# A change to a kernel

A Trainium2 kernel in raw Bass. Each change is traced through the code before it is run; then its result is given, and at the end why.

## The inputs

The reference program's inputs, by name, type and shape:

~~~text
x: float32 [4, 1024, 256]
ctx_2048: float32 [4, 77, 512]
mask_BxS2_ik0: int32 [4, 77]
L0_attn_Wq: float32 [256, 256]
L0_attn_bq: float32 [256]
L0_attn_Wk: float32 [256, 256]
L0_attn_bk: float32 [256]
L0_attn_Wv: float32 [256, 256]
L0_attn_bv: float32 [256]
L0_attn_Wo: float32 [256, 256]
L0_attn_bo: float32 [256]
L0_attn_ln_g: float32 [256]
L0_attn_ln_b: float32 [256]
L0_xattn_b: float32 [1]
L0_ffn_router_w: float32 [256, 8]
L0_ffn_up_w: float32 [8, 256, 1024]
L0_ffn_down_w: float32 [8, 1024, 256]
~~~

## The kernel

This version passes the check below. Parts that the changes do not touch are left out, as marked.

~~~python
from contextlib import ExitStack
import concourse.bass as bass
from concourse import mybir
F32 = mybir.dt.float32
F16 = mybir.dt.float16
BF16 = mybir.dt.bfloat16
I32 = mybir.dt.int32
ALU = mybir.AluOpType
ACT = mybir.ActivationFunctionType
AX_X = mybir.AxisListType.X
SUM = bass.bass_isa.ReduceOp.add
P = 128
B, N, C = 4, 1024, 256
CC = C // P
TB = N // P
NT = B * TB
LH, LD = 16, 16
HPC = P // LD
XH, XD = 8, 32
XPC = P // XD
KEYS = 77
CTX = 2 * C
EXP, TOPK, HID = 8, 4, 1024
HC = HID // P
SLOTS = 256
SB = SLOTS // P
ETILES = (TOPK * B * N + EXP * (SLOTS - 1)) // SLOTS
EBLOCKS = ETILES * SB
PAIRS = HC // 2
TRASH = SB * P
ROWS = B * N + TRASH
FLAT = XH * KEYS
FCH = -(-FLAT // P)
ROW = 2 * C + 2 * EXP
LN_EPS = 1e-5
MASKED = -1e30
XSCALE = 64.0
WTARGET = 2.0 ** 14
HTARGET = 2.0 ** 10
PARTS = 4
LOGIT0 = 1024 - 512 - XPC * KEYS
CONST_STEPS = 18 + 3 * FCH
PIECES = 4
EXPONENT = 0x7F800000
TRANS_SETUP = 4 * CC
# ... lines 46 to 53 stand in the diff
SPAN_MAX = max(b - a for a, b in SPAN)
# ... lines 55 to 68 stand in the diff
TILE_T = numbered(0, [("qkv", i) for i in range(TB)] + [u for u in UNITS if u[0] != "values"])
SMALL = numbered(2 * CC + 2, [u for u in UNITS if u[0] != "logits"])
def layer_kernel(nc, x, ctx, mask, Wq, bq, Wk, bk, Wv, bv, Wo, bo, ln_g, ln_b, xb, router, up, down, out):
    rows = nc.dram_tensor("token_rows", [ROWS, ROW // 2], F32, kind="Internal").ap()
    acc = nc.dram_tensor("token_sums", [ROWS, C], F32, kind="Internal").ap()
    with ExitStack() as all_:
        def keep(name, shape, dt):
            return all_.enter_context(nc.sbuf_tensor(name, shape, dt))
        k = {
            "wu": keep("w_up", [P, EXP, 2, CC, HID], F16),
            "wd": keep("w_down", [P, EXP, 2, HC, C], F16),
            "wpow": keep("w_pow", [P, 2 * EXP], F32),
            "rank": keep("rank", [P, EXP, NT], F32),
            "ident": keep("ident", [P, P], F32),
            "ones": keep("ones", [P, P], F32),
            "nhalf": keep("nhalf", [P, TB], F32),
        }
        attention(nc, k, rows, acc, x, ctx, mask, Wq, bq, Wk, bk, Wv, bv, Wo, bo, ln_g, ln_b, xb, router, up, down)
        with ExitStack() as plan:
            def tab(name, shape, dt):
                return plan.enter_context(nc.sbuf_tensor(name, shape, dt))
            k["slot_row"] = tab("slot_row", [P, EBLOCKS], I32)
            k["tile_expert"] = tab("tile_expert", [P, ETILES], I32)
# ... lines 92 to 98 left out
def attention(nc, k, rows, acc, x, ctx, mask, Wq, bq, Wk, bk, Wv, bv, Wo, bo, ln_g, ln_b, xb, router, up, down):
    st = ExitStack()
    with st:
# ... lines 102 to 109 left out
        Q = sb("Q", [P, TB, C])
        KZ = sb("KZ", [P, TB * (ROW // 2)])
        V = sb("V", [P, TB, CC, P + 1])
        K = KZ[:, 0:TB * C].rearrange("p (t c) -> p t c", c=C)
# ... lines 114 to 125 left out
        vx = sb("vx", [P, FCH, SPAN_MAX, XD + 1])
# ... lines 127 to 130 left out
        pr = sb("pr", [P, 2, XH, KEYS])
# ... lines 132 to 151 left out
        cmpa = sb("cmpa", [P, HT, EXP, EXP], BF16)
        cmpb = sb("cmpb", [P, HT, EXP, EXP], BF16)
# ... lines 154 to 168 left out
        zero32 = K[:, 2, :]
# ... lines 170 to 186 left out
        z_ready, x1_ready = sem("z_ready"), sem("x1_ready")
        lg_ready, xm_ready, xmb_ready, s_ready, p_ready = sem("lg_ready"), sem("xm_ready"), sem("xmb_ready"), sem("s_ready"), sem("p_ready")
        xr8_ready, r2_ready, x2_ready = sem("xr8_ready"), sem("r2_ready"), sem("x2_ready")
# ... lines 190 to 193 left out
        passed = {e: sem(f"passed_{i}") for i, e in enumerate((nc.gpsimd, nc.scalar, nc.vector, nc.sync))}
        x_in = x.rearrange("b (t p) c -> b p t c", p=P)
        rows_out = rows[0:B * N, :].rearrange("(b t p) r -> b p t r", p=P, t=TB)
        acc_out = acc[0:B * N, :].rearrange("(b t p) c -> b p t c", p=P, t=TB)
# ... lines 198 to 204 left out
        def trans_count(b, stage, i):
            return TRANS_SETUP + TRANS_BATCH * b + TRANS[stage, i] + 1
        def small_count(b, stage, i):
            return SMALL_SETUP + SMALL_BATCH * b + SMALL[stage, i] + 1
        block = st.enter_context(nc.Block())
        @block.sync
        def _(sp):
            for w, mat in enumerate((Wq, Wk, Wv, Wo)):
                sp.dma_start(w_nat[:, w, :, :], mat.rearrange("(o p) c -> p o c", p=P)).then_inc(setup_loaded, 16)
            for w, vec in enumerate((bq, bk, bv)):
# ... lines 215 to 219 left out
            sp.dma_start(rw[:, :, :], router.rearrange("(c p) e -> p c e", p=P)).then_inc(setup_loaded2, 16)
# ... lines 221 to 223 left out
            def load_values(of_batch):
                for c, p, h, key, n in SEGMENTS:
                    sp.dma_start(vx[p:p + n, c, h - SPAN[c][0], 0:XD], of_batch[key:key + n, C + h * XD:C + (h + 1) * XD]).then_inc(vx_loaded, 16)
# ... lines 227 to 229 left out
            for j in range(SB):
                sp.dma_start(rows[B * N + j * P:B * N + (j + 1) * P, :], zero16).then_inc(rows_stored[j], 16)
                sp.dma_start(acc[B * N + j * P:B * N + (j + 1) * P, :], zero32).then_inc(acc_stored[j], 16)
            sp.wait_ge(trans_ready, TRANS_SETUP)
            sp.dma_start(X[:, :, :], x_in[0]).then_inc(x_loaded, 16)
            def next_piece(b, q):
                sp.wait_ge(w_split, PARTS * (PIECES * b + (q + 1)))
                lone(sp)
                e, src = 2 * b + (q + 1) // 2, (up_in, down_in)[(q + 1) % 2]
                piece = one(src, e) if not isinstance(e, int) else src[e]
                sp.dma_start(W8[:, :].rearrange("p (c h) -> p c h", c=piece.shape[1]), piece).then_inc(w_loaded, 16)
            def store_x2(b, half):
                sp.wait_ge(x2_ready, TB * b + HT * (half + 1))
                lone(sp)
                at = slice(HT * half, HT * (half + 1))
                dst = acc_out[b] if isinstance(b, int) else one(acc_out, b)
                sp.dma_start(dst[:, at, :], Q[:, at, :]).then_inc(acc_stored[half], 16)
            def store_rows(b, half):
                sp.wait_ge(hi_ready, TB * b + HT * (half + 1))
                lone(sp)
                sp.wait_ge(lo_ready, TB * b + HT * (half + 1))
                lone(sp)
                sp.wait_ge(gates_ready, HALVES * b + half + 1)
                lone(sp)
                at = slice(HT * half, HT * (half + 1))
                dst = rows_out[b] if isinstance(b, int) else one(rows_out, b)
                sp.dma_start(dst[:, at, :], KZ[:, :].rearrange("p (t r) -> p t r", t=TB)[:, at, :]).then_inc(rows_stored[half], 16)
            with sp.Fori(0, B - 1) as b:
                next_piece(b, 0)
                next_piece(b, 1)
                next_piece(b, 2)
                sp.wait_ge(small_free, small_count(b, "proj", TB - 1))
                lone(sp)
                sp.dma_start(X[:, :, :], one(x_in, b + 1)).then_inc(x_loaded, 16)
                sp.dma_start(ctx_sb[:, :], one(ctx, b + 1)[:, 0:C]).then_inc(ctx_loaded, 16)
                sp.wait_ge(mask_ready, b + 1)
                lone(sp)
                sp.dma_start(mint[:, :], mask[bass.ds(b + 1, 1), :]).then_inc(mask_loaded, 16)
                store_x2(b, 0)
                store_rows(b, 0)
                store_x2(b, 1)
                load_values(one(ctx, b + 1))
                next_piece(b, 3)
                store_rows(b, 1)
            next_piece(B - 1, 0)
            next_piece(B - 1, 1)
            store_x2(B - 1, 0)
            store_rows(B - 1, 0)
            next_piece(B - 1, 2)
            store_x2(B - 1, 1)
            store_rows(B - 1, 1)
            for half in range(HALVES):
                sp.wait_ge(acc_stored[half], 16 * (B + 1))
                sp.wait_ge(rows_stored[half], 16 * (B + 1))
        @block.gpsimd
        def _(pool):
            steps = [0]
            def done(ins):
                steps[0] += 1
                ins.then_inc(consts, 1)
                pool.wait_ge(consts, steps[0])
            done(pool.memset(ident[:, :], 0.0))
            done(pool.affine_select(out=ident[:, :], in_=ident[:, :], compare_op=ALU.not_equal, fill=1.0,
                                    base=0, pattern=[[-1, P]], channel_multiplier=1))
            done(pool.memset(ones[:, :], 1.0))
            pool.memset(zero16, 0.0).then_inc(zeros_ready, 1)
            pool.memset(zero32, 0.0).then_inc(zeros_ready, 1)
            done(pool.memset(nhalf[:, :], -0.5))
            done(pool.memset(phalf[:, :], 0.5))
            done(pool.memset(one16[:, :], 1.0))
            done(pool.memset(V[:, :, :, P:P + 1], 1.0))
            done(pool.memset(vx[:, :, :, :], 0.0))
            for c, (h0, h1) in enumerate(SPAN):
                col = vx[:, c, 0:h1 - h0, XD]
                done(pool.memset(col, 1.0))
                done(pool.affine_select(out=col, in_=col, compare_op=ALU.is_ge, fill=0.0, base=c * P - h0 * KEYS,
# ... lines 306 to 308 left out
            for tile, heads, d in ((hsel, XPC, XD), (bsel, HPC, LD)):
# ... lines 310 to 333 left out
                                   at[:, 0, part * n:(part + 1) * n], ALU.subtract).then_inc(w_split, 1)
            def inverse_deviation(b, kind, i):
                pool.wait_ge(mv_ready[kind], TB * b + i + 1)
                lone(pool)
                pool.tensor_scalar(ve[:, kind, i:i + 1], mv[:, kind, i, 1:2], LN_EPS, None, ALU.add).then_inc(ve_ready[kind], 1)
                pool.wait_ge(ve_ready[kind], TB * b + i + 1)
                pool.tensor_tensor(rstd[:, kind, i:i + 1], ve[:, kind, i:i + 1], nhalf[:, 0:1], ALU.pow).then_inc(rstd_ready[kind], 1)
            with pool.Fori(0, B) as b:
                pool.wait_ge(mask_loaded, 16 * b + 16)
                lone(pool)
                pool.tensor_scalar(mrow[:, :], mint[:, :], -1.0, 1.0, ALU.mult, ALU.add).then_inc(pool_step, 1)
                pool.wait_ge(pool_step, 1 + b)
                lone(pool)
                for h in range(XPC):
                    ins = pool.tensor_scalar(mbf[:, h, :], mrow[:, :], MASKED, None, ALU.mult)
                ins.then_inc(mask_ready, 1)
                for i in range(TB):
                    if i == 0:
                        pool.wait_ge(small_free, SMALL_SETUP)
                    pool.wait_ge(trans_ready, trans_count(b, "qkv", i))
                    pool.tensor_tensor(X[:, i, :], X[:, i, :], cvec[:, :], ALU.add).then_inc(xc_ready, 1)
                    if i == FIRST_AT:
                        piece_norm(b, 0)
# ... lines 357 to 368 stand in the diff
                        inverse_deviation(b, 2, i)
                    for q in range(1, PIECES):
                        if step == SQUARE_AT[q]:
                            piece_norm(b, q)
                        if step - SPLIT_AT[q] in (0, 1):
                            for part in range(2):
                                split_low(b, q, 2 * (step - SPLIT_AT[q]) + part)
        @block.scalar
        def _(act):
            for w in range(4):
                for o in range(CC):
                    use = w * CC + o
                    act.wait_ge(trans_ready, use + 1)
                    dst = wqkv[:, :, w * C + o * P:w * C + (o + 1) * P] if w < 3 else woT[:, :, o * P:(o + 1) * P]
                    act.activation(dst, trans[use % 2][:, 0:CC, :], ACT.Copy).then_inc(trans_copied, 1)
            def copy_tile(b, stage, i, scale=1.0):
                act.wait_ge(trans_ready, trans_count(b, stage, i))
                act.activation(tT[:, TILE_T[stage, i] % 2, :, :], trans[TRANS[stage, i] % 2][:, 0:CC, :], ACT.Copy, scale=scale).then_inc(trans_copied, 1)
            def copy_probs(b, part, i):
                act.wait_ge(trans_ready, trans_count(b, part, i))
                rows_, at, n = (P, 0, 4) if part == "values" else (FLAT - 4 * P, 4, 1)
                act.activation(pT[0:rows_, i % 2, at:at + n, :], trans[TRANS[part, i] % 2][0:rows_, 0:n, :], ACT.Copy).then_inc(trans_copied, 1)
            def high_place(b, q):
# ... lines 392 to 400 left out
                    act.wait_ge(wsc_ready, PIECES * b + (q + 1))
                lone(act)
                act.activation(high_place(b, q)[:, at], W8[:, at], ACT.Copy, scale=wsc[:, 0:1])
                act.activation(W8[:, at], W8[:, at], ACT.Copy, scale=wsc[:, 0:1]).then_inc(whi_ready, 1)
            def shares(b, half):
                act.wait_ge(le_shift, HALVES * b + half + 1)
                at = slice(HT * half, HT * (half + 1))
                act.activation(le[:, at, :], le[:, at, :], ACT.Exp).then_inc(le_ready, 1)
            with act.Fori(0, B) as b:
                for i in range(TB + 2):
                    if i < TB:
                        copy_tile(b, "qkv", i)
                    if i >= 2:
                        act.wait_ge(qs_ready, TB * b + i - 1)
                        act.activation(Q[:, i - 2, :], Q[:, i - 2, :], ACT.Exp).then_inc(qe_ready, 1)
                    if i == FIRST_AT:
                        square_sum(b, 0)
                    if i - (FIRST_AT + 3) in range(PARTS):
                        split_high(b, 0, i - (FIRST_AT + 3))
                for g in range(2):
                    if g == 0:
                        act.wait_ge(ks_ready, b + 1)
                    else:
# ... lines 424 to 450 stand in the diff
                        if step - SPLIT_AT[q] in (0, 1):
                            split_high(b, q, 2 * (step - SPLIT_AT[q]) + 1)
                shares(b, 1)
        @block.vector
        def _(dve):
            def small_wait(b, s):
                dve.wait_ge(small_ready, SMALL_SETUP + SMALL_BATCH * b + s + 1)
                return small[(SMALL_SETUP + s) % 2]
            dve.wait_ge(setup_loaded2, 16 * 8)
            dve.wait_ge(consts, CONST_STEPS)
            for c in range(CC):
                dve.tensor_scalar(kdiag[:, c, :], ones[:, :], gb[:, 1, c:c + 1], None, ALU.mult).then_inc(lnbb_ready, 1)
            for c in range(CC):
                dve.wait_ge(small_ready, c + 1)
                dve.tensor_tensor(cvec[:, c * P:(c + 1) * P], small[c][:, 0:P], cvec[:, c * P:(c + 1) * P], ALU.add).then_inc(small_free, 1)
            for c in range(CC):
                dve.tensor_scalar(woT[:, c, :], woT[:, c, :], gb[:, 0, c:c + 1], None, ALU.mult).then_inc(woT_ready, 1)
            def scale(b, q):
                n = PIECES * b + q
                at = k["wpow"][:, bass.ds(n, 1)]
                dve.wait_ge(wnorm_ready, n + 1)
                dve.tensor_scalar(wcl[:, :], wnorm[:, :], 1e-18, None, ALU.max).then_inc(wstep, 1)
                dve.wait_ge(wstep, 3 * n + 1)
# ... lines 474 to 479 left out
            def stats(b, kind, i, src):
                n = TB * b + i
                dve.bn_stats(stat[:, kind, i % 2, :], src).then_inc(stat_ready[kind], 1)
                dve.wait_ge(stat_ready[kind], n + 1)
                lone(dve)
                dve.bn_aggr(mv[:, kind, i, :], stat[:, kind, i % 2, :]).then_inc(mv_ready[kind], 1)
            def norm(b, kind, i, tile, ready):
                dve.wait_ge(rstd_ready[kind], TB * b + i + 1)
                dve.tensor_scalar(tile, tile, mv[:, kind, i, 0:1], rstd[:, kind, i:i + 1], ALU.subtract, ALU.mult).then_inc(ready, 1)
            def take_out(b, i):
                n = TB * b + i
                o = small_wait(b, SMALL["out", i])[:, 0:CC * (P + HPC)].rearrange("p (c m) -> p c m", c=CC)
                rd = rden[:, i % 2, :].rearrange("p (c h) -> p c h", c=CC)
                dve.reciprocal(rd, o[:, :, P:P + HPC]).then_inc(rden_ready, 1)
                dve.wait_ge(rden_ready, n + 1)
                dve.tensor_tensor(K[:, i, :].rearrange("p (c h d) -> p c h d", c=CC, h=HPC),
                                  o[:, :, 0:P].rearrange("p c (h d) -> p c h d", h=HPC),
                                  rd.unsqueeze(3).to_broadcast([P, CC, HPC, LD]), ALU.mult).then_inc(small_free, 1)
                dve.wait_ge(small_free, small_count(b, "out", i))
                stats(b, 0, i, K[:, i, :])
            def take_proj(b, i):
                n = TB * b + i
                y = small_wait(b, SMALL["proj", i])
                dve.wait_ge(xc_ready, n + 1)
                dve.tensor_tensor(V[:, i, :, 0:P], y[:, 0:C].rearrange("p (c d) -> p c d", c=CC),
                                  X[:, i, :].rearrange("p (c d) -> p c d", c=CC), ALU.add).then_inc(small_free, 1)
                dve.wait_ge(small_free, small_count(b, "proj", i))
                stats(b, 1, i, V[:, i, :, 0:P])
            def take_logits(b, i):
                n = TB * b + i
                lg = big[i % 2][:, LOGIT0:LOGIT0 + XH * KEYS].rearrange("p (h k) -> p h k", h=XH)
                dve.wait_ge(lg_ready, n + 1)
                dve.tensor_reduce(xm[:, i % 2, :], lg, AX_X, ALU.max).then_inc(xm_ready, 1)
                dve.wait_ge(xm_ready, n + 1)
                dve.tensor_scalar(xmb[:, i % 2, :], xm[:, i % 2, :], bcol[:, 0:1], None, ALU.add).then_inc(xmb_ready, 1)
                dve.wait_ge(xmb_ready, n + 1)
                dve.scalar_tensor_tensor(out=pr[:, i % 2, :, :], in0=lg, scalar=bcol[:, 0:1],
                                         in1=xmb[:, i % 2, :].unsqueeze(2).to_broadcast([P, XH, KEYS]),
                                         op0=ALU.add, op1=ALU.subtract).then_inc(s_ready, 1)
            def take_values(b, i):
                n = TB * b + i
                o = small_wait(b, SMALL["values", i])[:, 0:XH * (XD + 1)].rearrange("p (h m) -> p h m", h=XH)
                dve.reciprocal(xr8[:, i % 2, :].unsqueeze(2), o[:, :, XD:XD + 1]).then_inc(xr8_ready, 1)
                dve.wait_ge(xr8_ready, n + 1)
                dve.tensor_tensor(Q[:, i, :].rearrange("p (h d) -> p h d", h=XH), o[:, :, 0:XD],
                                  xr8[:, i % 2, :].unsqueeze(2).to_broadcast([P, XH, XD]), ALU.mult).then_inc(small_free, 1)
            def take_router(b, i):
                dve.wait_ge(hi_ready, TB * b + i + 1)
                dve.scalar_tensor_tensor(out=XR[:, i, C:2 * C], in0=Q[:, i, :], scalar=XSCALE, in1=XR[:, i, 0:C],
                                         op0=ALU.mult, op1=ALU.subtract).then_inc(lo_ready, 1)
                lg8 = small_wait(b, SMALL["router", i])
                dve.tensor_copy(L[:, i, :], lg8[:, 0:EXP]).then_inc(small_free, 1)
            def choose(b, half):
                at = slice(HT * half, HT * (half + 1))
                dve.wait_ge(small_free, small_count(b, "router", HT * (half + 1) - 1))
                Lh, lmh = L[:, at, :], lm[:, at]
                lj = Lh.unsqueeze(2).to_broadcast([P, HT, EXP, EXP])
                le_ = Lh.unsqueeze(3).to_broadcast([P, HT, EXP, EXP])
# ... lines 538 to 542 left out
                dve.tensor_tensor(le[:, at, :], Lh, lmh.unsqueeze(2).to_broadcast([P, HT, EXP]), ALU.subtract).then_inc(le_shift, 1)
                dve.wait_ge(route_step, r0 + 3)
                dve.tensor_tensor(cmpb[:, :, :, :], cmpb[:, :, :, :], lower[:, :, :].unsqueeze(1).to_broadcast([P, HT, EXP, EXP]), ALU.mult).then_inc(route_step, 1)
# ... lines 546 to 550 left out
                dve.tensor_copy(k["rank"][:, :, bass.ds(TB * b + HT * half, HT)].rearrange("p e t -> p t e"), rk[:, at, :])
            def gates(b, half):
                at = slice(HT * half, HT * (half + 1))
# ... lines 554 to 562 left out
                dve.tensor_tensor(XR[:, at, 2 * C:ROW].bitcast(F32), le[:, at, :],
                                  gsum[:, 1, at].unsqueeze(2).to_broadcast([P, HT, EXP]), ALU.mult).then_inc(gates_ready, 1)
# ... lines 565 to 567 left out
            with dve.Fori(0, B) as b:
# ... lines 569 to 572 left out
                for i in range(TB):
                    n = TB * b + i
                    if i % HT == 0:
                        dve.wait_ge(rows_stored[i // HT], 16 * (b + 1))
                        dve.wait_ge(acc_stored[i // HT], 16 * (b + 1))
                    src = big[i % 2]
                    dve.wait_ge(qkv_ready, n + 1)
                    dve.tensor_tensor(Q[:, i, :], src[:, 0:C], bias[:, 0:C], ALU.add).then_inc(qk_ready, 1)
                    dve.tensor_tensor(K[:, i, :], src[:, C:2 * C], bias[:, C:2 * C], ALU.add).then_inc(qk_ready, 1)
                    dve.tensor_tensor(V[:, i, :, 0:P], src[:, 2 * C:3 * C].rearrange("p (c d) -> p c d", c=CC),
                                      bias[:, 2 * C:3 * C].rearrange("p (c d) -> p c d", c=CC), ALU.add).then_inc(v_ready, 1)
                    q3 = Q[:, i, :].rearrange("p (h d) -> p h d", h=LH)
                    dve.wait_ge(qk_ready, 2 * n + 2)
                    dve.tensor_reduce(qm[:, i % 2, :], q3, AX_X, ALU.max).then_inc(qm_ready, 1)
                    if i == 0:
                        dve.tensor_copy(kmx[:, :], K[:, 0, :]).then_inc(kmx_ready, 1)
                    else:
                        dve.wait_ge(kmx_ready, n)
                        dve.tensor_tensor(kmx[:, :], kmx[:, :], K[:, i, :], ALU.max).then_inc(kmx_ready, 1)
                    dve.wait_ge(qm_ready, n + 1)
                    dve.tensor_tensor(q3, q3, qm[:, i % 2, :].unsqueeze(2).to_broadcast([P, LH, LD]), ALU.subtract).then_inc(qs_ready, 1)
                    if i == FIRST_AT + 2:
                        scale(b, 0)
                km = small_wait(b, CC)
                dve.tensor_reduce(km2[:, :], km[:, 0:C].rearrange("p (c t) -> p c t", c=CC), AX_X, ALU.max).then_inc(small_free, 1)
                dve.wait_ge(small_free, SMALL_SETUP + SMALL_BATCH * b + CC + 1)
                for c in range(CC):
                    dve.tensor_scalar(kdiag[:, c, :], ident[:, :], km2[:, c:c + 1], None, ALU.mult).then_inc(kdiag_ready, 1)
                kb = small_wait(b, CC + 1)
                for g in range(2):
                    dve.tensor_tensor(K[:, 4 * g:4 * g + 4, :], K[:, 4 * g:4 * g + 4, :],
                                      kb[:, 0:C].unsqueeze(1).to_broadcast([P, 4, C]), ALU.subtract
                                      ).then_inc((ks_ready, small_free)[g], 1)
                for c in range(CC):
                    sp_ = small_wait(b, CC + 2 + c)
                    dve.reciprocal(rst[:, c:c + 1], sp_[:, P:P + 1]).then_inc(rst_ready, 1)
                    dve.wait_ge(rst_ready, CC * b + c + 1)
                    dve.scalar_tensor_tensor(out=state[:, c, 0:P].rearrange("p (h d) -> p h d", h=HPC),
                                             in0=sp_[:, 0:P].rearrange("p (h d) -> p h d", h=HPC), scalar=rst[:, c:c + 1],
# ... lines 612 to 642 stand in the diff
        @block.tensor
        def _(pe):
            pe.wait_ge(consts, CONST_STEPS)
            pe.wait_ge(setup_loaded, 16 * 4)
            for w in range(4):
                for o in range(CC):
                    use = w * CC + o
                    if use >= 2:
                        pe.wait_ge(trans_copied, use - 1)
                    for c in range(CC):
                        ins = pe.transpose(trans[use % 2][:, c, :], w_nat[:, w, o, c * P:(c + 1) * P], ident[:, :])
                    ins.then_inc(trans_ready, 1)
            pe.wait_ge(trans_copied, TRANS_SETUP)
            pe.wait_ge(lnbb_ready, CC)
            for half in range(CC):
                for c in range(CC):
                    ins = pe.matmul(small[half][:, 0:P], kdiag[:, c, :], woT[:, c, half * P:(half + 1) * P],
                                    start=(c == 0), stop=(c == CC - 1))
                ins.then_inc(small_ready, 1)
            with pe.Fori(0, B) as b:
                def turn_tile(stage, i, src):
                    pe.wait_ge(trans_copied, trans_count(b, stage, i) - 2)
                    for c in range(CC):
                        ins = pe.transpose(trans[TRANS[stage, i] % 2][:, c, :], src(c), ident[:, :])
                    ins.then_inc(trans_ready, 1)
                def turned(stage, i):
                    pe.wait_ge(trans_copied, trans_count(b, stage, i))
                    return tT[:, TILE_T[stage, i] % 2, :, :]
# ... lines 671 to 673 left out
                def turn(stage, i):
                    if stage == "out":
                        pe.wait_ge(qe_ready, TB * b + i + 1)
                        turn_tile(stage, i, lambda c: Q[:, i, c * P:(c + 1) * P])
                    elif stage == "proj":
                        pe.wait_ge(z_ready, TB * b + i + 1)
                        turn_tile(stage, i, lambda c: K[:, i, c * P:(c + 1) * P])
                    elif stage == "logits":
                        pe.wait_ge(x1_ready, TB * b + i + 1)
                        turn_tile(stage, i, lambda c: V[:, i, c, 0:P])
                    elif stage == "router":
                        pe.wait_ge(x2_ready, TB * b + i + 1)
                        turn_tile(stage, i, lambda c: Q[:, i, c * P:(c + 1) * P])
                    else:
                        pe.wait_ge(p_ready, TB * b + i + 1)
                        flat = pr[:, i % 2, :, :].rearrange("p h k -> p (h k)")
                        for part, chunks in (("values", range(4)), ("values2", range(4, FCH))):
                            pe.wait_ge(trans_copied, trans_count(b, part, i) - 2)
                            for c in chunks:
                                n = min(P, FLAT - c * P)
                                ins = pe.transpose(trans[TRANS[part, i] % 2][0:n, c % 4, :], flat[:, c * P:c * P + n], ident[:, :])
                            ins.then_inc(trans_ready, 1)
                def multiply(stage, i):
                    if stage == "out":
                        qT = turned(stage, i)
                        if i == 0:
                            pe.wait_ge(small_free, SMALL_SETUP + SMALL_BATCH * b + 2 * CC + 2)
                        dst = small_slot(SMALL[stage, i])
                        for c in range(CC):
                            ins = pe.matmul(dst[:, c * (P + HPC):(c + 1) * (P + HPC)], qT[:, c, :], state[:, c, :], start=True, stop=True)
                        ins.then_inc(small_ready, 1)
                    elif stage == "proj":
                        zT = turned(stage, i)
                        if i == 0:
                            pe.wait_ge(woT_ready, CC)
                        dst = small_slot(SMALL[stage, i])
                        for c in range(CC):
                            ins = pe.matmul(dst[:, 0:C], zT[:, c, :], woT[:, c, :], start=(c == 0), stop=(c == CC - 1))
                        ins.then_inc(small_ready, 1)
                    elif stage == "logits":
                        x1T = turned(stage, i)
                        if i == 0:
                            pe.wait_ge(mask_ready, b + 1)
                        if i >= 2:
                            pe.wait_ge(s_ready, TB * b + i - 1)
                        for c in range(CC):
                            dst = big[i % 2][:, LOGIT0 + c * XPC * KEYS:LOGIT0 + (c + 1) * XPC * KEYS]
                            pe.matmul(dst, x1T[:, c, :], kbd[:, c, :, :].rearrange("p h k -> p (h k)"), start=True, stop=False)
                            ins = pe.matmul(dst, one16[:, :], mbf[:, :, :].rearrange("p h k -> p (h k)"), start=False, stop=True)
                        ins.then_inc(lg_ready, 1)
                    elif stage == "values":
                        if i == 0:
                            pe.wait_ge(vx_loaded, 16 * len(SEGMENTS) * (b + 1))
                        pe.wait_ge(trans_copied, trans_count(b, "values2", i))
                        dst = small_slot(SMALL[stage, i])
                        for c, (h0, h1) in enumerate(SPAN):
                            n = min(P, FLAT - c * P)
                            ins = pe.matmul(dst[:, h0 * (XD + 1):h1 * (XD + 1)], pT[0:n, i % 2, c, :],
                                            vx[0:n, c, 0:h1 - h0, :].rearrange("p h d -> p (h d)"),
                                            start=(c == 0), stop=(c == FCH - 1), skip_group_check=True)
                        ins.then_inc(small_ready, 1)
                    else:
                        x2T = turned(stage, i)
                        dst = small_slot(SMALL[stage, i])
                        for c in range(CC):
                            ins = pe.matmul(dst[:, 0:EXP], x2T[:, c, :], rw[:, c, :], start=(c == 0), stop=(c == CC - 1))
                        ins.then_inc(small_ready, 1)
# ... lines 741 to 747 left out
                    if i >= 1:
                        j = i - 1
                        xT = turned("qkv", j)
                        if j >= 2:
                            pe.wait_ge(v_ready, TB * b + j - 1)
                        for c in range(CC):
                            pe.matmul(big[j % 2][:, 0:2 * C], xT[:, c, :], wqkv[:, c, 0:2 * C], start=(c == 0), stop=(c == CC - 1))
                        for c in range(CC):
                            ins = pe.matmul(big[j % 2][:, 2 * C:3 * C], xT[:, c, :], wqkv[:, c, 2 * C:3 * C], start=(c == 0), stop=(c == CC - 1))
                        ins.then_inc(qkv_ready, 1)
                pe.wait_ge(kmx_ready, TB * b + TB)
                km = small_slot(CC)
                for c in range(CC):
                    ins = pe.transpose(km[:, c * P:(c + 1) * P], kmx[:, c * P:(c + 1) * P], ident[:, :])
                ins.then_inc(small_ready, 1)
                pe.wait_ge(kdiag_ready, CC * b + CC)
                pe.matmul(small_slot(CC + 1)[:, 0:C], ones[:, :], kdiag[:, :, :].rearrange("p c t -> p (c t)"),
                          start=True, stop=True).then_inc(small_ready, 1)
                pe.wait_ge(v_ready, TB * b + TB)
                turn(*UNITS[0])
                for c in range(CC):
                    dst = small_slot(CC + 2 + c)
                    for i in range(TB):
                        if c == 0 and i % 4 == 0:
# ... lines 772 to 783 stand in the diff
        def sb(name, shape, dt=F32):
            return st.enter_context(nc.sbuf_tensor(name, shape, dt))
        def sem(name):
            return st.enter_context(nc.semaphore(name))
        PER = N * B // SLOTS
        HALF = NT // 2
        rank, ones, ident = k["rank"], k["ones"], k["ident"]
        chosen = sb("chosen", [P, EXP, NT])
        before = sb("before", [P, P])
        reset = sb("reset", [P, EXP, NT])
        incl = sb("incl", [P, EXP, NT])
        pos = sb("pos", [P, EXP, NT])
        picked = sb("picked", [P, NT, EXP])
        steps256 = sb("steps256", [P, PER])
        cmpt = sb("cmpt", [P, EXP, PER])
        tiles = sb("tiles", [P, EXP])
        endt = sb("endt", [P, EXP])
        start = sb("start", [P, EXP])
        posk = sb("posk", [P, TOPK, NT])
        posi = sb("posi", [P, TOPK, NT], I32)
        hii = sb("hii", [P, TOPK, NT], I32)
        loi = sb("loi", [P, TOPK, NT], I32)
        hif = sb("hif", [P, TOPK, NT], F16)
        lof = sb("lof", [P, TOPK, NT], F16)
        io = sb("io", [P, EBLOCKS], I32)
        iof = sb("iof", [P, EBLOCKS])
        values = sb("values", [P, EBLOCKS, NT], F16)
# ... lines 811 to 836 left out
        def _(pool):
# ... lines 838 to 854 left out
            done(pool.iota(padi[:, :].rearrange("p (t j) -> p t j", j=SB), pattern=[[0, ETILES], [P, SB]],
                           base=B * N + 1, channel_multiplier=1))
# ... lines 857 to 877 left out
        def _(act):
            act.wait_ge(made, MADE_FIRST)
            act.activation(values[:, :, :], iof[:, :].unsqueeze(2).to_broadcast([P, EBLOCKS, NT]), ACT.Copy).then_inc(values_ready, 1)
        @block.vector
        def _(dve):
# ... lines 883 to 925 left out
            for j in range(TOPK):
# ... lines 927 to 930 left out
                dve.tensor_tensor(lo_is[:, :, :], values[:, 0:P, :], lof[:, j, :].unsqueeze(1).to_broadcast([P, P, NT]),
                                  ALU.is_equal).then_inc(is_ready, 1)
                dve.tensor_tensor(hi_hot[:, j % 2, :, :], values[:, :, :], hif[:, j, :].unsqueeze(1).to_broadcast([P, EBLOCKS, NT]),
# ... lines 934 to 956 left out
def experts(nc, k, rows, acc):
    st = ExitStack()
    with st:
# ... lines 960 to 985 left out
        passed = {e: sem(f"tiles_passed_{i}") for i, e in enumerate((nc.gpsimd, nc.scalar))}
# ... lines 987 to 1036 left out
        def _(pe):
# ... lines 1038 to 1076 left out
            def turn(t, par, half, more=True, prior=(True, True)):
                up_products(t, par, half, expert_of(t))
                if more:
                    row_transposes(t + 1, 1 - par, half + par)
                down_products(t - 1, 1 - par, half, expert_of(t - 1), prior[0])
# ... lines 1082 to 1084 left out
            turn(1, 1, 0, prior=(False, True))
            turn(2, 0, 1, prior=(False, True))
            turn(3, 1, 1)
            with pe.Fori(2, (ETILES - 1) // 2) as u:
                for par in range(2):
                    turn(2 * u + par, par, u)
            last = ETILES - 1
            for t in range(2 * (last // 2), ETILES):
                turn(t, t % 2, t // 2, more=t + 1 < ETILES)
# ... lines 1094 to 1168 left out
def last_norm(nc, k, acc, out):
    st = ExitStack()
    with st:
        def sem(name):
            return st.enter_context(nc.semaphore(name))
        GROUPS = B
# ... lines 1175 to 1183 left out
        a = acc[0:B * N, :].rearrange("(t p) c -> p t c", p=P)
# ... lines 1185 to 1217 left out
_OUTS = [((B, N, C), "float32")]
def kernel(**inputs):
# ... lines 1220 to 1229 left out
    for i, (shape, dtype) in enumerate(_OUTS):
# ... lines 1231 to 1235 left out
~~~

## The check

Each version is built for the chip and then run in the instruction-level simulator with its race detector on. The run must end, and the outputs must be finite and agree with the reference within bounds. A version can fail by a data race, a semaphore race, a deadlock, NaN or inf, wrong values, a read of memory that it has not written, or a refusal by the build. The simulator fills memory that was never written with NaN and refuses most reads of bytes that still belong to an earlier tile.

## Change 1, to the kernel above

~~~diff
--- before.py
+++ after.py
@@ -46,8 +46,8 @@
 TRANS_BATCH = 7 * TB
 SMALL_SETUP = CC
 SMALL_BATCH = CC + 2 + CC + 4 * TB
-STAGES = ("out", "proj", "logits", "values", "router")
-STEPS = TB + len(STAGES) - 1
+LAG = {"out": 0, "proj": 2, "logits": 4, "values": 5, "router": 7}
+STEPS = TB + LAG["router"]
 HALVES = 2
 HT = TB // HALVES
 SPAN = [(c * P // KEYS, -(-min((c + 1) * P, FLAT) // KEYS)) for c in range(FCH)]
@@ -55,14 +55,17 @@
 SEGMENTS = [(c, max(c * P, h * KEYS) - c * P, h, max(c * P, h * KEYS) - h * KEYS,
              min((c + 1) * P, (h + 1) * KEYS) - max(c * P, h * KEYS))
             for c in range(FCH) for h in range(*SPAN[c])]
-SQUARE_AT = {1: 0, 2: 4, 3: 8}
-SCALE_AT = {1: 1, 2: 5, 3: 9}
-SPLIT_AT = {1: 2, 2: 6, 3: 10}
+SQUARE_AT = {1: 0, 2: 5, 3: 10}
+SCALE_AT = {1: 2, 2: 6, 3: 11}
+SPLIT_AT = {1: 3, 2: 8, 3: 12}
 FIRST_AT = 2
 def pipeline():
-    return [(stage, step - lag) for step in range(STEPS) for lag, stage in enumerate(STAGES) if 0 <= step - lag < TB]
+    return [(stage, step - lag) for step in range(STEPS) for stage, lag in LAG.items() if 0 <= step - lag < TB]
 def numbered(first, names):
     return {name: first + n for n, name in enumerate(names)}
+def tile_of(stage, step):
+    i = step - LAG[stage]
+    return [i] if 0 <= i < TB else []
 UNITS = pipeline()
 TRANS = numbered(0, [("qkv", i) for i in range(TB)]
                  + [(part, i) for stage, i in UNITS for part in ((stage,) if stage != "values" else ("values", "values2"))])
@@ -357,12 +360,11 @@
                 for part in range(PARTS):
                     split_low(b, 0, part)
                 for step in range(STEPS):
-                    if step < TB:
-                        inverse_deviation(b, 0, step)
-                    if 0 <= step - 1 < TB:
-                        inverse_deviation(b, 1, step - 1)
-                    i = step - 3
-                    if 0 <= i < TB:
+                    for i in tile_of("out", step):
+                        inverse_deviation(b, 0, i)
+                    for i in tile_of("proj", step):
+                        inverse_deviation(b, 1, i)
+                    for i in tile_of("values", step):
                         pool.wait_ge(small_free, small_count(b, "values", i))
                         pool.tensor_tensor(Q[:, i, :].rearrange("p (c d) -> p c d", c=CC), Q[:, i, :].rearrange("p (c d) -> p c d", c=CC),
                                            V[:, i, :, 0:P], ALU.add).then_inc(r2_ready, 1)
@@ -424,27 +426,26 @@
                         act.wait_ge(small_free, SMALL_SETUP + SMALL_BATCH * b + CC + 2)
                     act.activation(K[:, g * 4:g * 4 + 4, :], K[:, g * 4:g * 4 + 4, :], ACT.Exp).then_inc(ke_ready, 1)
                 for step in range(STEPS):
-                    if step < TB:
-                        copy_tile(b, "out", step)
-                    if 0 <= step - 1 < TB:
-                        copy_tile(b, "proj", step - 1)
-                    if step == TB:
+                    for i in tile_of("out", step):
+                        copy_tile(b, "out", i)
+                    for i in tile_of("proj", step):
+                        copy_tile(b, "proj", i)
+                    if step == LAG["router"] + HT:
                         shares(b, 0)
                     for q in range(1, PIECES):
                         if step - SPLIT_AT[q] in (0, 1):
                             split_high(b, q, 2 * (step - SPLIT_AT[q]))
-                    if 0 <= step - 2 < TB:
-                        copy_tile(b, "logits", step - 2, XD ** -0.5)
-                    if 0 <= step - 3 < TB:
-                        copy_probs(b, "values", step - 3)
-                        copy_probs(b, "values2", step - 3)
-                    i = step - 4
-                    if 0 <= i < TB:
+                    for i in tile_of("logits", step):
+                        copy_tile(b, "logits", i, XD ** -0.5)
+                    for i in tile_of("values", step):
+                        copy_probs(b, "values", i)
+                        copy_probs(b, "values2", i)
+                    for i in tile_of("router", step):
                         copy_tile(b, "router", i)
                         act.activation(XR[:, i, 0:C], Q[:, i, :], ACT.Copy, scale=XSCALE).then_inc(hi_ready, 1)
-                    if 0 <= step - 2 < TB:
-                        act.wait_ge(s_ready, TB * b + step - 1)
-                        act.activation(pr[:, (step - 2) % 2, :, :], pr[:, (step - 2) % 2, :, :], ACT.Exp).then_inc(p_ready, 1)
+                    for i in tile_of("logits", step):
+                        act.wait_ge(s_ready, TB * b + i + 1)
+                        act.activation(pr[:, i % 2, :, :], pr[:, i % 2, :, :], ACT.Exp).then_inc(p_ready, 1)
                     for q in range(1, PIECES):
                         if step == SQUARE_AT[q]:
                             square_sum(b, q)
@@ -612,31 +613,31 @@
                                              in1=bsel[:, :].unsqueeze(2).to_broadcast([P, HPC, LD]),
                                              op0=ALU.mult, op1=ALU.mult).then_inc(small_free, 1)
                 for step in range(STEPS):
-                    if step < TB:
-                        take_out(b, step)
-                    if 0 <= step - 4 < TB:
-                        norm(b, 2, step - 4, Q[:, step - 4, :], x2_ready)
-                    if 0 <= step - 1 < TB:
-                        take_proj(b, step - 1)
-                    if step < TB:
-                        norm(b, 0, step, K[:, step, :], z_ready)
-                    if 0 <= step - 2 < TB:
-                        take_logits(b, step - 2)
-                    if 0 <= step - 1 < TB:
-                        norm(b, 1, step - 1, V[:, step - 1, :, 0:P], x1_ready)
-                    if 0 <= step - 3 < TB:
-                        take_values(b, step - 3)
-                    if 0 <= step - 4 < TB:
-                        take_router(b, step - 4)
-                    if 0 <= step - 3 < TB:
-                        dve.wait_ge(r2_ready, TB * b + step - 2)
-                        stats(b, 2, step - 3, Q[:, step - 3, :])
+                    for i in tile_of("out", step):
+                        take_out(b, i)
+                    for i in tile_of("values", step - 1):
+                        norm(b, 2, i, Q[:, i, :], x2_ready)
+                    for i in tile_of("proj", step):
+                        take_proj(b, i)
+                    for i in tile_of("out", step):
+                        norm(b, 0, i, K[:, i, :], z_ready)
+                    for i in tile_of("logits", step):
+                        take_logits(b, i)
+                    for i in tile_of("proj", step):
+                        norm(b, 1, i, V[:, i, :, 0:P], x1_ready)
+                    for i in tile_of("values", step):
+                        take_values(b, i)
+                    for i in tile_of("router", step):
+                        take_router(b, i)
+                    for i in tile_of("values", step):
+                        dve.wait_ge(r2_ready, TB * b + i + 1)
+                        stats(b, 2, i, Q[:, i, :])
                     for q in range(1, PIECES):
                         if step == SCALE_AT[q]:
                             scale(b, q)
-                    if step == HT + 3:
+                    if step == LAG["router"] + HT - 1:
                         choose(b, 0)
-                    if step == HT + 4:
+                    if step == LAG["router"] + HT:
                         gates(b, 0)
                 choose(b, 1)
                 gates(b, 1)
@@ -772,12 +773,14 @@
                             pe.wait_ge(ke_ready, 2 * b + i // 4 + 1)
                         ins = pe.matmul(dst[:, 0:P + 1], K[:, i, c * P:(c + 1) * P], V[:, i, c, :], start=(i == 0), stop=(i == TB - 1))
                     ins.then_inc(small_ready, 1)
-                for n in range(1, len(UNITS) - 1):
-                    turn(*UNITS[n])
-                    multiply(*UNITS[n - 1])
-                multiply(*UNITS[-2])
-                turn(*UNITS[-1])
-                multiply(*UNITS[-1])
+                for n in range(1, len(UNITS) + 1):
+                    same = n < len(UNITS) and UNITS[n][0] == UNITS[n - 1][0]
+                    if same:
+                        multiply(*UNITS[n - 1])
+                    if n < len(UNITS):
+                        turn(*UNITS[n])
+                    if not same:
+                        multiply(*UNITS[n - 1])
 def routing(nc, k):
     st = ExitStack()
     with st:
~~~

### Trace

1. The hunks in order.
- Constants: `STAGES` becomes `LAG` (out 0, proj 2, logits 4, values 5, router 7). `STEPS` goes from 12 to 15.
- `SQUARE_AT`, `SCALE_AT` and `SPLIT_AT` for weight pieces 1..3 become 0/5/10, 2/6/11 and 3/8/12. `UNITS` is reordered, and `TRANS`, `TILE_T` and `SMALL` with it.
- gpsimd: `inverse_deviation` and the residual add follow `tile_of` (`ve`, `rstd`, `Q`, `V`).
- scalar: the copies (`tT`, `pT`, `XR`, `pr`) follow `tile_of`; `shares(b, 0)` moves to step 11.
- vector: take/norm/stats follow `tile_of`; `choose(b, 0)` moves to step 10 and `gates(b, 0)` to step 11.
- tensor: the turn/multiply order gets a `same` case (`trans`, `small`, `big`).
- The sync queue is not changed.

2. Unit order. Steps 0 and 1 give out0, out1. Step 2 gives out2, proj0; step 4 gives out4, proj2, logits0; step 7 gives out7, proj5, logits3, values2, router0; step 12 gives values7, router5; steps 13 and 14 give router6 and router7. That is 40 units. `TRANS` has 8 + 32 + 16 = 56 = `TRANS_BATCH`. `SMALL` has 6 + 32 = 38 = `SMALL_BATCH`. Both are even, so the slot parities hold across batches.

3. Does ACT overwrite a `tT` slot still in use? ACT's copy for unit n waits for its `trans_ready`, raised by turn(n). Multiply(n-2) is issued before turn(n) in both branches. The Trainium skill on TensorE says matmuls start and complete in program order, so that increment comes after the reads of the slot. With `same`, multiply(n-1) is earlier still. Closed.

4. Tensor waits for the first trips. n=1: multiply(out0), turn(out1). n=2: multiply(out1), turn(out2). n=3: turn(proj0) waits `z_ready` 1, from `norm(b, 0, 0, ...)` in vector step 0, which needs only out0. Then multiply(out2). No cycle. Middle, step 8: turn(proj6) waits z of tile 6 (vector step 6). turn(logits4) waits x1 of tile 4 (vector step 6). turn(values3) waits p of tile 3 (scalar step 7). turn(router1) waits x2 of tile 1 (vector step 7). All come from earlier steps.

5. Last trips: n=38 does multiply(router5), turn(router6); n=39 does multiply(router6), turn(router7); n=40 has `same` false and only multiplies router7. x2 of tile 7 comes from vector step 13 and `take_router` of tile 7 is step 14. Closed.

6. `pr[:, i % 2]`: `take_logits(b, i)` waits `lg_ready`, raised by multiply(logits i), which is issued after turn(values i-2) and, where it is in that step, turn(values i-1). In-order completion protects the old probabilities. `big[i % 2]` keeps `pe.wait_ge(s_ready, TB * b + i - 1)`. Closed.

7. `KZ` aliasing, if `XR` is the row view of `KZ` (its definition is left out): row i covers floats 264i..264i+263, touching K tiles i and i+1. `XR` row i is first written in scalar step i+7 after `trans_ready` for router i; K tile i+1 was transposed at step i+3. The PE order protects it.

8. `choose(b, 0)` at step 10 waits for the small slot of router 3. `take_router` of tile 3 is at step 3+7 = 10, just before it. `shares(b, 0)` in scalar step 11 waits `le_shift`, raised in vector step 10. Taken alone this closes.

9. Weight pieces in the loop batches: `next_piece(b, q)` waits `w_split >= 4*(4b+q+1)` and then loads piece q+1 into the one `W8`. Piece 1 is split in steps 3 and 4, piece 2 is squared at 5. Piece 2 is split in 8 and 9, piece 3 is squared at 10. Inside `sp.Fori(0, B - 1)` the calls for q = 0, 1, 2 come before any store, so piece 3 arrives without needing a late step.

10. The last batch has another sync order: `next_piece(B - 1, 1)`, `store_x2(B - 1, 0)`, `store_rows(B - 1, 0)`, then `next_piece(B - 1, 2)`. With b = 3 that last call loads piece 3, index n = 15. Can piece 3 be needed before `store_rows(B - 1, 0)` can pass? `store_rows` executes `sp.wait_ge(gates_ready, HALVES * b + half + 1)`, value 7, raised by `gates(3, 0)`.

11. Vector step 11: the loop `if step == SCALE_AT[q]: scale(b, q)` runs `scale(3, 3)` first, and `if step == LAG["router"] + HT: gates(b, 0)` comes after it on the same queue. `scale` executes `dve.wait_ge(wnorm_ready, n + 1)`, value 16. That is the norm of piece 15. Its producer's body is left out, but `scale` takes one count per piece and piece 15's data reaches `W8` only through `next_piece(3, 2)`.

12. This closes a ring. Vector `scale(3, 3)` waits for the norm of piece 15; that norm needs the load; the sync queue issues the load only after `gates_ready` reaches 7; the increment sits behind `scale(3, 3)` on the vector queue.

13. A second ring, on scalar: `square_sum(3, 3)` is at the end of step 10 and `shares(3, 0)` in step 11. The square needs piece 15 in `W8`, while `gates` multiplies the exponentiated `le` that `shares` makes. The wait lines inside `square_sum` and `gates` are left out, but the data dependence is the same.

14. Compare the old numbers. `shares(b, 0)` ran at step 8 before the step-8 `square_sum`; `gates(b, 0)` ran at vector step 8; `scale(b, 3)` at step 9. There `gates_ready` could reach 7 before anything needed piece 15. The new gates step 11 with `SQUARE_AT[3]` 10 and `SCALE_AT[3]` 11 reverses both orders.

15. Could the norm of piece 15 be reached with stale data? If the unseen code lacked the load wait, `W8` would be read in a race with its DMA in every batch of the passing kernel too. `w_loaded` is incremented at each load, so a wait on it is the consistent reading.

16. Weighing: buffer reuse and PE order in the new pipeline close. The final batch's sync order meets the later gates and the ring is independent of timing, in batch 3 after three complete batches. The forecast is a hang: sync on `gates_ready`, vector on `wnorm_ready` (or on an earlier result of the stalled scalar queue), scalar on the load of the last piece.

Verdict before the run: it deadlocks (chance of passing: 4 in 100).

### Result

The version deadlocked.

~~~text
DeadlockException: Deadlock detected!
simulate(): machine quiescent with 10 timeline(s) still parked — deadlock:
  Core 0: PE waits for ACT, ACT waits for SP, SP waits for DVE, DVE waits for PE.
  The program has branches, so an instruction said to be still to come may never run.
  Core 0: PE is stuck at I-2784 (Matmult, kernel.py:695): trans_copied (Sem113) is 223 and must be >= 224. ACT I-881 (Activation, kernel.py:388) adds 1 on each pass of its loop, and ACT is stuck in that loop at I-1255; 55 more instructions would add to it.
  Core 0: ACT is stuck at I-1255 (EventSemaphore, just before kernel.py:399): w_loaded (Sem107) is 240 and must be >= 256. SP I-287 (DMACopy, kernel.py:243) would add 16, but comes 3 instructions after I-283, where SP is stuck.
  Core 0: SP is stuck at I-283 (EventSemaphore, just before kernel.py:259): gates_ready (Sem164) is 6 and must be >= 7. DVE I-2030 (TensorTensor, kernel.py:564) adds 1 on each pass of its loop, and DVE is stuck in that loop at I-1972; 1 more instruction would add to it.
  Core 0: DVE is stuck at I-1972 (TensorReduce, kernel.py:513): lg_ready (Sem150) is 31 and must be >= 32. PE I-242
~~~

## Trying a fix

Steps 10 and 13 found this. ACT lacks piece 15 (`w_loaded` 240, needs 256); SP waits for `gates_ready` 7; DVE's `lg_ready` 31 of 32 needs PE, which needs ACT's next copy. The repair must issue that load before the stores, as the loop does.

~~~diff
--- before.py
+++ after.py
@@ -277,7 +277,7 @@
             next_piece(B - 1, 0)
             next_piece(B - 1, 1)
+            next_piece(B - 1, 2)
             store_x2(B - 1, 0)
             store_rows(B - 1, 0)
-            next_piece(B - 1, 2)
             store_x2(B - 1, 1)
             store_rows(B - 1, 1)
~~~

The moved load waits only for `w_split` 60, reached by the splits of steps 8 and 9, which need no store of this batch. Piece 15 then arrives without `gates_ready`. Counts are unchanged, and no later batch overwrites `Q` or `KZ` before the final store waits. The three loop batches already use this order. The remaining risk is a race or a wrong value in the last steps that the deadlock hid. Chance of passing: 91 in 100.

The patched version passed the check.

The run confirms the moved load: the patched version passed, though it was not run on a chip. It cures the fault, because no store of the last batch now stands before the load of piece 15. It adds one order: the first store of `Q` in the last batch is now issued only after the wait for `w_split` 60. Placing the load between `store_x2(B - 1, 0)` and `store_rows(B - 1, 0)` would also break the ring, untested.

## Why change 1 failed

The deciding rule is from the code: each queue runs in order, and the last load sat behind a wait that itself needs the load. Before the change, scalar step 8 ran `shares(b, 0)` ahead of the square of piece 3, and `gates(b, 0)` ran in vector step 8, so the stores could pass first.

A chip would be harmed too (not run): the Trainium skill on debugging hangs lists unsatisfiable semaphore waits as a cause of hangs.

The trace in hindsight. The forecast of a hang was right. Steps 10 and 13 decided it, and step 13's "second ring" is nearest to the reported one.

Step 16 is false in its first choice, "vector on `wnorm_ready`": DVE stopped on `lg_ready`, before `scale(3, 3)`. Its bracket, "an earlier result of the stalled scalar queue", fits, through PE, which step 16 does not name. The wait that step 12 describes was therefore not reached.

Steps 11, 13 and 15 leaned on left-out bodies. The message settles step 15's doubt: ACT does wait for `w_loaded`. Step 7's aliasing rests on a view that is left out; the patched version's pass shows no fault there.

To carry over. When the steps of a software pipeline move, compare each sync-queue wait with the loads queued behind it, in the code after the loop as well as in the loop: no load may stand behind a result that the compute queues reach only after they need that load.
